# Second attention: output projection planned in two token halves, and the pacing of the value products

A Trainium2 kernel in raw Bass, reviewed for correctness before it was run.

## The reference

~~~python
import numpy as np
import jax
import jax.numpy as jnp
def _softmax(x, axis=-1):
    return jax.nn.softmax(x, axis=axis)
def _gelu(x):
    return jax.nn.gelu(x, approximate=True)
def _silu(x):
    return jax.nn.silu(x)
def _sigmoid(x):
    return jax.nn.sigmoid(x)
def _layernorm(x, axis=-1, eps=1e-05):
    m = jnp.mean(x, axis=axis, keepdims=True)
    v = jnp.var(x, axis=axis, keepdims=True)
    return (x - m) / jnp.sqrt(v + eps)
def _scatter_add(tgt, idx, src, axis=0):
    return tgt.at[idx].add(src)
def _segment_sum(src, seg, n):
    return jax.ops.segment_sum(src, seg, n)
kernel_name = 'mk_seq_postln_d2_jaxref_r8_8f329f'
def setup_inputs(seed: int=0):
    np.random.seed(seed)
    _w = jnp.asarray
    def _L0_attn_setup():
        import jax, jax.numpy as jnp
        import numpy as np
        B, N, E, H = (1, 512, 256, 16)
        D = E // H
        DEGREE = 4
        LN_EPS = 1e-05
        ROPE_BASE = 10000.0
        def rope_cos_sin(n, d):
            inv_freq = 1.0 / ROPE_BASE ** (jnp.arange(0, d, 2, dtype=jnp.float32) / d)
            t = jnp.arange(n, dtype=jnp.float32)[:, None] * inv_freq[None, :]
            return (jnp.cos(t), jnp.sin(t))
        def apply_rope(x, cos, sin):
            x1, x2 = jnp.split(x, 2, axis=-1)
            c = cos[None, :, None, :]
            s = sin[None, :, None, :]
            return jnp.concatenate([x1 * c - x2 * s, x1 * s + x2 * c], axis=-1)
        def layernorm(x, scale, bias, eps=LN_EPS):
            m = jnp.mean(x, axis=-1, keepdims=True)
            v = jnp.var(x, axis=-1, keepdims=True)
            return (x - m) * jax.lax.rsqrt(v + eps) * scale + bias
        def polynomial_attention(q, k, v, degree, is_causal):
            a = jnp.einsum('bhnd,bhmd->bhnm', q, k) ** degree
            if is_causal:
                a = jnp.tril(a)
            denom = jnp.sum(a, axis=-1, keepdims=True)
            return jnp.einsum('bhnm,bhmd->bhnd', a / denom, v)
        key = jax.random.key(seed)
        k0, k1, k2 = jax.random.split(key, 3)
        x = jax.random.normal(k0, (B, N, E), dtype=jnp.float32)
        w_qkv = jax.random.normal(k1, (E, 3 * E), dtype=jnp.float32) * (1.0 / np.sqrt(E))
        w_out = jax.random.normal(k2, (E, E), dtype=jnp.float32) * (1.0 / np.sqrt(E))
        ln_scale = jnp.ones((D,), dtype=jnp.float32)
        ln_bias = jnp.zeros((D,), dtype=jnp.float32)
        return {'x': x, 'w_qkv': w_qkv, 'w_out': w_out, 'ln_scale': ln_scale, 'ln_bias': ln_bias}
    _L0_attn_in = _L0_attn_setup()
    def _L0_ffn_setup():
        import jax, jax.numpy as jnp
        import numpy as np
        B, S, D, FF, E = (4, 256, 256, 1024, 2)
        key = jax.random.key(seed)
        k0, k1, k2, k3, k4 = jax.random.split(key, 5)
        s = 0.02
        return {'hidden_states': jax.random.normal(k0, (B, S, D), jnp.float32), 'gate_w': jax.random.normal(k1, (E, D), jnp.float32) * s, 'w_gate': jax.random.normal(k2, (E, FF, D), jnp.float32) * s, 'w_up': jax.random.normal(k3, (E, FF, D), jnp.float32) * s, 'w_down': jax.random.normal(k4, (E, D, FF), jnp.float32) * s}
    _L0_ffn_in = _L0_ffn_setup()
    def _L1_attn_setup():
        import jax, jax.numpy as jnp
        import numpy as np
        import math
        FRAME_SIZE = 72
        GAMMA = 0.5
        NUM_HEADS = 32
        def rotate_half(x):
            x1, x2 = jnp.split(x, 2, axis=-1)
            return jnp.concatenate([-x2, x1], axis=-1)
        def apply_rope(x, freqs):
            return x * jnp.cos(freqs) + rotate_half(x) * jnp.sin(freqs)
        def rope_freqs(length, dim):
            theta = 10000.0 ** (-jnp.arange(0, dim, 2, dtype=jnp.float32) / dim)
            f = jnp.arange(length, dtype=jnp.float32)[:, None] * theta[None, :]
            return jnp.concatenate([f, f], axis=-1)
        key = jax.random.key(seed)
        ks = jax.random.split(key, 9)
        B, T, C = (2, 256, 256)
        s = 0.02
        return {'hidden_states': jax.random.normal(ks[0], (B, T, C), jnp.float32), 'Wq': jax.random.normal(ks[1], (C, C), jnp.float32) * s, 'bq': jnp.zeros((C,), jnp.float32), 'Wk': jax.random.normal(ks[2], (C, C), jnp.float32) * s, 'bk': jnp.zeros((C,), jnp.float32), 'Wv': jax.random.normal(ks[3], (C, C), jnp.float32) * s, 'bv': jnp.zeros((C,), jnp.float32), 'Wo': jax.random.normal(ks[4], (C, C), jnp.float32) * s, 'bo': jnp.zeros((C,), jnp.float32)}
    _L1_attn_in = _L1_attn_setup()
    def _L1_ffn_setup():
        import jax, jax.numpy as jnp
        import numpy as np
        HID = 256
        N_EXP = 32
        F_EXP = 96
        TOP_K = 6
        F_SH = 192
        B, S = (1, 128)
        key = jax.random.key(seed)
        ks = jax.random.split(key, 8)
        s = 0.02
        return {'hidden_states': jax.random.normal(ks[0], (B, S, HID), dtype=jnp.float32), 'gate_w': jax.random.normal(ks[1], (HID, N_EXP), dtype=jnp.float32) * s, 'wg': jax.random.normal(ks[2], (N_EXP, HID, F_EXP), dtype=jnp.float32) * s, 'wu': jax.random.normal(ks[3], (N_EXP, HID, F_EXP), dtype=jnp.float32) * s, 'wd': jax.random.normal(ks[4], (N_EXP, F_EXP, HID), dtype=jnp.float32) * s, 'sg': jax.random.normal(ks[5], (HID, F_SH), dtype=jnp.float32) * s, 'su': jax.random.normal(ks[6], (HID, F_SH), dtype=jnp.float32) * s, 'sd': jax.random.normal(ks[7], (F_SH, HID), dtype=jnp.float32) * s}
    _L1_ffn_in = _L1_ffn_setup()
    _d = {'L0_attn_x': _L0_attn_in['x'], 'L0_attn_w_qkv': _L0_attn_in['w_qkv'], 'L0_attn_w_out': _L0_attn_in['w_out'], 'L0_attn_ln_scale': _L0_attn_in['ln_scale'], 'L0_attn_ln_bias': _L0_attn_in['ln_bias'], 'L0_ffn_gate_w': _L0_ffn_in['gate_w'], 'L0_ffn_w_gate': _L0_ffn_in['w_gate'], 'L0_ffn_w_up': _L0_ffn_in['w_up'], 'L0_ffn_w_down': _L0_ffn_in['w_down'], 'L1_attn_Wq': _L1_attn_in['Wq'], 'L1_attn_bq': _L1_attn_in['bq'], 'L1_attn_Wk': _L1_attn_in['Wk'], 'L1_attn_bk': _L1_attn_in['bk'], 'L1_attn_Wv': _L1_attn_in['Wv'], 'L1_attn_bv': _L1_attn_in['bv'], 'L1_attn_Wo': _L1_attn_in['Wo'], 'L1_attn_bo': _L1_attn_in['bo'], 'L1_ffn_gate_w': _L1_ffn_in['gate_w'], 'L1_ffn_wg': _L1_ffn_in['wg'], 'L1_ffn_wu': _L1_ffn_in['wu'], 'L1_ffn_wd': _L1_ffn_in['wd'], 'L1_ffn_sg': _L1_ffn_in['sg'], 'L1_ffn_su': _L1_ffn_in['su'], 'L1_ffn_sd': _L1_ffn_in['sd']}
    _x0 = _d['L0_attn_x']
    _d['L0_attn_x'] = jax.random.normal(jax.random.fold_in(jax.random.key(seed), 1), (2, 1024, 256), dtype=_x0.dtype)
    del _x0
    return _d
def reference(L0_attn_x, L0_attn_w_qkv, L0_attn_w_out, L0_attn_ln_scale, L0_attn_ln_bias, L0_ffn_gate_w, L0_ffn_w_gate, L0_ffn_w_up, L0_ffn_w_down, L1_attn_Wq, L1_attn_bq, L1_attn_Wk, L1_attn_bk, L1_attn_Wv, L1_attn_bv, L1_attn_Wo, L1_attn_bo, L1_ffn_gate_w, L1_ffn_wg, L1_ffn_wu, L1_ffn_wd, L1_ffn_sg, L1_ffn_su, L1_ffn_sd):
    def _L0_attn_ref(x, w_qkv, w_out, ln_scale, ln_bias):
        import jax, jax.numpy as jnp
        import numpy as np
        B, N, E, H = (1, 512, 256, 16)
        D = E // H
        DEGREE = 4
        LN_EPS = 1e-05
        ROPE_BASE = 10000.0
        def rope_cos_sin(n, d):
            inv_freq = 1.0 / ROPE_BASE ** (jnp.arange(0, d, 2, dtype=jnp.float32) / d)
            t = jnp.arange(n, dtype=jnp.float32)[:, None] * inv_freq[None, :]
            return (jnp.cos(t), jnp.sin(t))
        def apply_rope(x, cos, sin):
            x1, x2 = jnp.split(x, 2, axis=-1)
            c = cos[None, :, None, :]
            s = sin[None, :, None, :]
            return jnp.concatenate([x1 * c - x2 * s, x1 * s + x2 * c], axis=-1)
        def layernorm(x, scale, bias, eps=LN_EPS):
            m = jnp.mean(x, axis=-1, keepdims=True)
            v = jnp.var(x, axis=-1, keepdims=True)
            return (x - m) * jax.lax.rsqrt(v + eps) * scale + bias
        def polynomial_attention(q, k, v, degree, is_causal):
            a = jnp.einsum('bhnd,bhmd->bhnm', q, k) ** degree
            if is_causal:
                a = jnp.tril(a)
            denom = jnp.sum(a, axis=-1, keepdims=True)
            return jnp.einsum('bhnm,bhmd->bhnd', a / denom, v)
        b, n, e = x.shape
        proj = x @ w_qkv
        q, k, v = jnp.split(proj, 3, axis=-1)
        q = q.reshape(b, n, H, D)
        k = k.reshape(b, n, H, D)
        v = v.reshape(b, n, H, D)
        cos, sin = rope_cos_sin(n, D)
        q = apply_rope(q, cos, sin)
        k = apply_rope(k, cos, sin)
        q = q.transpose(0, 2, 1, 3)
        k = k.transpose(0, 2, 1, 3)
        v = v.transpose(0, 2, 1, 3)
        q = layernorm(q, ln_scale, ln_bias)
        k = layernorm(k, ln_scale, ln_bias)
        out = polynomial_attention(q, k, v, DEGREE, True)
        out = out.transpose(0, 2, 1, 3).reshape(b, n, e)
        out = out @ w_out
        return out
    def _L0_ffn_ref(hidden_states, gate_w, w_gate, w_up, w_down):
        import jax, jax.numpy as jnp
        import numpy as np
        B, S, D, FF, E = (4, 256, 256, 1024, 2)
        b, s, d = hidden_states.shape
        x = hidden_states.reshape(-1, d)
        logits = x @ gate_w.T
        probs = jax.nn.softmax(logits.astype(jnp.float32), axis=-1)
        sel = jnp.argmax(probs, axis=-1)
        top_w = jnp.take_along_axis(probs, sel[:, None], axis=-1)
        onehot = jax.nn.one_hot(sel, gate_w.shape[0], dtype=x.dtype)
        g = jnp.einsum('td,efd->etf', x, w_gate)
        u = jnp.einsum('td,efd->etf', x, w_up)
        h = jax.nn.silu(g) * u
        y = jnp.einsum('etf,edf->etd', h, w_down)
        out = jnp.einsum('etd,te->td', y, onehot * top_w)
        return out.reshape(b, s, d)
    def _L1_attn_ref(hidden_states, Wq, bq, Wk, bk, Wv, bv, Wo, bo):
        import jax, jax.numpy as jnp
        import numpy as np
        import math
        FRAME_SIZE = 72
        GAMMA = 0.5
        NUM_HEADS = 32
        def rotate_half(x):
            x1, x2 = jnp.split(x, 2, axis=-1)
            return jnp.concatenate([-x2, x1], axis=-1)
        def apply_rope(x, freqs):
            return x * jnp.cos(freqs) + rotate_half(x) * jnp.sin(freqs)
        def rope_freqs(length, dim):
            theta = 10000.0 ** (-jnp.arange(0, dim, 2, dtype=jnp.float32) / dim)
            f = jnp.arange(length, dtype=jnp.float32)[:, None] * theta[None, :]
            return jnp.concatenate([f, f], axis=-1)
        B, T, C = hidden_states.shape
        H = NUM_HEADS
        dh = C // H
        def split_heads(x):
            return x.reshape(B, T, H, dh).transpose(0, 2, 1, 3)
        q = split_heads(hidden_states @ Wq.T + bq)
        k = split_heads(hidden_states @ Wk.T + bk)
        v = split_heads(hidden_states @ Wv.T + bv)
        freqs_abs = rope_freqs(T, dh)[None, None]
        q = apply_rope(q, freqs_abs)
        k = apply_rope(k, freqs_abs)
        temporal_ids = jnp.floor((jnp.arange(T) // FRAME_SIZE).astype(jnp.float32) * GAMMA).astype(jnp.int32)
        n_temp = int(math.floor((T - 1) // FRAME_SIZE * GAMMA)) + 1
        freqs_temp = rope_freqs(n_temp, dh)[temporal_ids][None, None]
        q = apply_rope(q, freqs_temp)
        k = apply_rope(k, freqs_temp)
        scores = jnp.einsum('bhqd,bhkd->bhqk', q, k) / math.sqrt(dh)
        causal = jnp.tril(jnp.ones((T, T), dtype=bool))
        scores = jnp.where(causal[None, None], scores, -jnp.inf)
        weights = jax.nn.softmax(scores, axis=-1)
        out = jnp.einsum('bhqk,bhkd->bhqd', weights, v)
        out = out.transpose(0, 2, 1, 3).reshape(B, T, H * dh)
        return out @ Wo.T + bo
    def _L1_ffn_ref(hidden_states, gate_w, wg, wu, wd, sg, su, sd):
        import jax, jax.numpy as jnp
        import numpy as np
        HID = 256
        N_EXP = 32
        F_EXP = 96
        TOP_K = 6
        F_SH = 192
        B, S = (1, 128)
        orig_shape = hidden_states.shape
        x = hidden_states.reshape(-1, HID)
        scores = jax.nn.sigmoid(x @ gate_w)
        topk_w, topk_i = jax.lax.top_k(scores, TOP_K)
        topk_w = topk_w / (jnp.sum(topk_w, axis=-1, keepdims=True) + 1e-20)
        combine = jnp.sum(jax.nn.one_hot(topk_i, N_EXP, dtype=topk_w.dtype) * topk_w[..., None], axis=1)
        g = jnp.einsum('td,edf->tef', x, wg)
        u = jnp.einsum('td,edf->tef', x, wu)
        act = jax.nn.silu(g) * u
        routed = jnp.einsum('tef,efd,te->td', act, wd, combine)
        routed = routed.reshape(orig_shape)
        shared = jax.nn.silu(hidden_states @ sg) * (hidden_states @ su) @ sd
        return routed + shared
    x = L0_attn_x
    x = _layernorm(x + _L0_attn_ref(x, L0_attn_w_qkv, L0_attn_w_out, L0_attn_ln_scale, L0_attn_ln_bias), axis=-1)
    x = _layernorm(x + _L0_ffn_ref(x, L0_ffn_gate_w, L0_ffn_w_gate, L0_ffn_w_up, L0_ffn_w_down), axis=-1)
    x = _layernorm(x + _L1_attn_ref(x, L1_attn_Wq, L1_attn_bq, L1_attn_Wk, L1_attn_bk, L1_attn_Wv, L1_attn_bv, L1_attn_Wo, L1_attn_bo), axis=-1)
    x = _layernorm(x + _L1_ffn_ref(x, L1_ffn_gate_w, L1_ffn_wg, L1_ffn_wu, L1_ffn_wd, L1_ffn_sg, L1_ffn_su, L1_ffn_sd), axis=-1)
    return x
_drawn_inputs = setup_inputs
def setup_inputs(seed=0):
    import zlib
    import numpy as np
    out = dict(_drawn_inputs(seed))
    spreads = {'L0_attn_ln_scale': (1.0, 0.2),
     'L0_attn_ln_bias': (0.0, 0.281),
     'L1_attn_bq': (0.0, 0.8),
     'L1_attn_bk': (0.0, 0.8),
     'L1_attn_bv': (0.0, 0.1),
     'L1_attn_bo': (0.0, 0.1)}
    factors = {'L0_ffn_gate_w': 3.898,
     'L0_ffn_w_gate': 2.885,
     'L0_ffn_w_up': 2.851,
     'L0_ffn_w_down': 2.853,
     'L1_attn_Wq': 8.0,
     'L1_attn_Wk': 8.0,
     'L1_attn_Wv': 4.342,
     'L1_ffn_gate_w': 8.0,
     'L1_ffn_wg': 8.0,
     'L1_ffn_wu': 8.0,
     'L1_ffn_wd': 8.0,
     'L1_ffn_sg': 3.927,
     'L1_ffn_su': 3.859,
     'L1_ffn_sd': 3.86}
    for name, (base, spread) in spreads.items():
        noise = np.random.default_rng([zlib.crc32(name.encode()), seed]).standard_normal(out[name].shape)
        drawn = base * np.exp(spread * noise) if base else spread * noise
        out[name] = jnp.asarray(drawn.astype(out[name].dtype))
    for name, factor in factors.items():
        out[name] = (out[name] * factor).astype(out[name].dtype)
    return out
~~~

## The kernel before

This version passed the check below.

Parts that the change does not touch are left out, as marked.

~~~python
from contextlib import ExitStack
from itertools import count, zip_longest
import numpy as np
import concourse.bass as bass
from concourse import mybir
F32 = mybir.dt.float32
F32R = mybir.dt.float32r
BF16 = mybir.dt.bfloat16
I32 = mybir.dt.int32
ALU = mybir.AluOpType
ACT = mybir.ActivationFunctionType
X_AXIS = mybir.AxisListType.X
XY_AXES = mybir.AxisListType.XY
P = 128
BATCH, SEQ, CH = 2, 1024, 256
TILES = SEQ // P
HALF = TILES // 2
ALL_TILES = BATCH * TILES
KB = CH // P
BANK = 512
QCH = 512
EPS = 1e-5
ROOT_STEPS = ("product", "square", "less", "first", "product 2", "square 2", "less 2", "times 2", "plus 2", "root")
FIRST_ROOT = 0x5F1FFFF9
ROOT_A, ROOT_B = 0.703952253, 2.38924456
ROOT_SCALE = (0.375 * ROOT_A) ** -2
WEIGHTS_AHEAD = 2
MANY, WIDTH, SHARED = 32, 96, 192
GATED = 2 * WIDTH
PER_EXPERT = KB * GATED + CH
ROTATING = 6
TOP_K = 6
SLOTS = SEQ + P
SORTED_TILES = SLOTS // P
GROUP = 3
ROW = CH + 2 * MANY
MANY_TILES = BATCH * SEQ * TOP_K // P + MANY
PAIRS = MANY_TILES // 2
SURE_PAIRS = -((MANY * (P - 1) - SEQ * TOP_K) // P) // 2
FIRST_PAIRS = (SEQ * TOP_K // P + MANY) // 2
FIRST_ROW = MANY_TILES * P
PE_ADDS = (8, 10, 12, 14)
IDLE_PRODUCTS = 48
SHARED_BLOCKS = (("gate", "up"), ("gate",))
HALF_ROWS = slice(P // 2, P)
KEPT_BUSY = (8, 9, 10, 11, 12, 13, 14, 15)
PARTS = ((0, 0, TILES), (1, 0, HALF), (1, HALF, HALF))
MASKED = -1e30
EXP_SHIFT = -24.0
TURNED_ON_POOL = (4, 5)
DMA = 16
# ... lines 52 to 130 left out
class SortedExperts:
    KEPT = (
# ... lines 133 to 164 left out
class SparseExperts:
    KEPT = (
# ... lines 167 to 218 left out
MAX_PLANS = {
# ... lines 220 to 229 left out
FIRST_PLANS, LATER_PLANS = (3, 0, 1), (8, 9, 4, 5, 6, 7)
WITHOUT_MAXIMA = (6, 12)
PLAN_OF_STEP = (3, 0, 1, 8, 9, None, 4, 5, 6, 7)
MAX_BANK = 4
# ... lines 234 to 236 left out
FIRST_STEPS = ((0, 0), (0, 1), (0, 2), (1, 0), (1, 4), (1, 1), (1, 5), (1, 2), (1, 6), (1, 3))
RAISED_ON_ACT = ((1, 1, 2), (1, 2, 2), (1, 3, 0))
MIXED_STEPS = ((0, 0), (1, 0), (0, 1), (0, 2), (1, 1), (1, 4), (1, 5), (1, 2), (1, 6), (1, 3))
CUT_PLACES = (((2.5, 3, 3.5, 4, 5, 7.5), (4.5, 5, 7.6, 7.7, 8, 9.9)), ((0, 1, 2, 2.0, 4, 6.5), (4, 4.5, 6.6, 6.7, 7.5, 9.5)))
# ... lines 241 to 266 left out
def build_program(nc, ins, out):
    ctx = ExitStack()
    with ctx:
        def sb(name, shape, dt=F32, stack=ctx):
            return stack.enter_context(nc.sbuf_tensor(name, shape, dt))
        def signal(name, engine, step=1):
            return Signal(ctx.enter_context(nc.semaphore(name)), engine, step)
        psum = ctx.enter_context(nc.psum_tensor("psum", [P, 8 * BANK], F32))
        def pair_of_banks(slot, n=1024):
            return psum[:, slot * 1024:slot * 1024 + n]
        rows = sb("rows", [P, ALL_TILES, ROW])
# ... lines 278 to 319 left out
        sorted_x, sorted_y = ([nc.dram_tensor(f"{name}_{b}", (SLOTS, CH), F32, kind="Internal").ap() for b in range(BATCH)]
                              for name in ("sorted_x", "sorted_y"))
        many_x = nc.dram_tensor("many_x", (MANY_TILES * P, ROW), F32, kind="Internal").ap()
        results = nc.dram_tensor("results", (FIRST_ROW + BATCH * SEQ * TOP_K, CH), F32, kind="Internal").ap()
# ... lines 324 to 371 left out
        def walk(work_of):
# ... lines 373 to 438 left out
            def plan_attention(A, start, late=(), during=None, tail=(), amid=None):
                tail = list(tail)
                L, poly = A.layer, not A.softmax
                HG = A.group
# ... lines 443 to 481 left out
                for b in range(BATCH):
# ... lines 483 to 625 left out
                    due, o_turn, chunk_weighed, steps_done = [], {}, {}, count()
                    def weigh(entry):
                        quad, c, step, slot, ready, _ = entry
                        due.remove(entry)
# ... lines 630 to 647 left out
                    def weights(quad, c, step, maxima=((), ())):
# ... lines 649 to 681 left out
                        if keys[0][0] >= 4 * c and poly:
                            for key, _ in keys:
                                masked = mark(pool_raised, L, b, quad, c, step, "masked", key)
                            do("mask_weights", A=A, b=b, quad=quad, c=c, step=step, p_slot=p_slot, ready=tuple(ready))
                            ready = [masked]
                        n = next(steps_done)
                        due.append((quad, c, step, p_slot, tuple(ready), n))
                        weigh_due(n)
                    def normalize(quad, t0=0, t1=TILES):
                        for entry in [e for e in due if e[0] == quad and e[1] * 4 < t1]:
                            weigh(entry)
                        oc, _, o_ready = o_turn[quad]
                        pair, pair_free = pairs.take()
# ... lines 695 to 700 left out
                        do("normalize", A=A, b=b, quad=quad, t0=t0, t1=t1, oc=oc, o_ready=tuple(o_ready), pair=pair,
                           pair_free=pair_free, before=(*before, *late))
                        return done
                    out_turned = {}
                    def turn_out(c, ready):
                        cols = slice(c * 512, (c + 1) * 512)
                        out_turned[c] = plan_to_channels(("ao", L, b, c), [A.ao[:, 4 * c + i, :] for i in range(4)],
                                                         A.xt_hi[:, :, cols], A.xt_lo[:, :, cols], (ready,),
                                                         (latest["PE"],))
                    def project_out(c):
                        slot, slot_free = pairs.take()
                        g = 2 * b + c
                        mark(projected, L, b, "out", c)
                        done = mark(added, L, g)
                        pairs.give(slot, done)
                        do("project_out", A=A, b=b, c=c, slot=slot, slot_free=slot_free, turned_out=out_turned[c],
                           wo_ready=wo_ready, x_before=x_ready[g])
                        x_ready[g] = (done,)
                        norms_due.append(g)
                    def first_max(plan):
                        for unit in max_units((plan,)):
                            max_unit(0, unit)
                    for t in range(TILES + 2):
                        parts = [project(t)] if t < TILES else []
                        if poly:
                            parts += [spread(t - 1)] if 1 <= t <= TILES else []
                            parts += [scale(t - 2)] if 2 <= t else []
                        for _ in zip_longest(*parts):
                            pass
                        if tail:
                            tail.pop(0)()
                        if poly and t == HALF + 3:
                            for g in (0, 1):
                                cut(g, 0, HALF, hurry=True)
                                turn(g, 0, HALF)
                        if A.softmax and t == HALF + 1:
                            cut(0, 0, HALF, hurry=True)
                            turn(0, 0, HALF)
                        if A.softmax and HALF + 1 < t < TILES:
                            first_max(FIRST_PLANS[t - HALF - 2])
                    if A.softmax:
                        cut(0, HALF, TILES, hurry=True)
                        turn(0, HALF, TILES)
                        first_max(FIRST_PLANS[2])
                        cut_max(0, 0)
# ... lines 746 to 817 left out
            def plan_second_attention(A, start, late, w_ready, during, tail, amid):
# ... lines 819 to 944 left out
                def turn_max(G, half):
# ... lines 946 to 957 left out
                    do("turn_max", A=A, b=b, g=g, half=half, slot=slot, pair=pair, pair_free=pair_free, q_slot=q_slot,
                       q_free=q_free, before=start)
                due, o_turn, out_open, closed_for = [], {}, [True], [0]
                def keep_busy(n):
                    if out_open[0] is not None:
# ... lines 963 to 965 left out
                    closed_for[0] += 1
                def weigh():
                    G, c, step, part, slot, ready = due.pop(0)
                    b, quad = divmod(G, quads)
                    bank_free = o_free[0] if step == 0 and part == 0 else ()
                    done = mark(weighed, L, b, quad, c, step, part)
                    if part:
                        probs_ring.give(slot, done)
                    closes, oc, oc_free = part and step == len(key_steps(c)) - 1, None, ()
                    out_open[0] = None if closes else False
                    closed_for[0] = 0
                    if closes:
                        if c == 0:
                            o_turn[G] = (*oc_ring.take(), [])
                        oc, oc_free = o_turn[G][0:2]
                        o_out = mark(act_copied, "o", L, b, quad, c)
                        o_turn[G][2].append(o_out)
                        o_free[0] = (o_out,)
                    do("weigh", A=A, b=b, quad=quad, c=c, step=step, part=part, slot=slot, waits=(*ready, *bank_free),
                       first=step == 0 and part == 0, closes=closes, oc=oc, oc_free=oc_free)
                def weigh_due(half):
                    while due and len(due) > 2 * WEIGHTS_AHEAD - 1 - half + 2 * (due[0][1:4] == (0, 0, 0)):
                        weigh()
                def weights(G, c, step, maxima):
                    b, quad = divmod(G, quads)
                    keys, _ = key_steps(c)[step]
                    p_slot, p_free = probs_ring.take()
                    ready = []
                    for h0 in (0, 2):
                        slot, slot_free = pairs.take()
                        q_slot, _, q_ready = qt_at["max", G]
                        k_slot, _, k_ready = kt_at[G]
                        gone = mark(scored, L, b, quad, c, step, h0)
                        done = mark(exped, L, b, quad, c, step, h0)
                        pairs.give(slot, done)
                        ready.append(done)
                        if c == 1 and step == len(key_steps(c)) - 1 and h0:
                            kt_ring.give(k_slot, gone)
                            max_ring.give(q_slot, gone)
                        units = maxima[h0 // 2]
                        if G in KEPT_BUSY or (G and out_open[0] is None):
                            keep_busy(1)
                        do("scores", A=A, b=b, quad=quad, c=c, step=step, h0=h0, p_slot=p_slot, p_free=p_free, slot=slot,
                           slot_free=slot_free, q_slot=2 + q_slot, k_slot=k_slot, rows_ready=(q_ready[c], *k_ready),
                           qk_done=(), on_act=False, before=start, maxima=max_places(*units[0]) if units else None)
# ... lines 1011 to 1015 left out
                    if keys[0][0] >= 4 * c:
                        for key, _ in keys:
                            masked = mark(pool_raised, L, b, quad, c, step, "masked", key)
                        do("mask_weights", A=A, b=b, quad=quad, c=c, step=step, p_slot=p_slot, ready=tuple(ready))
                        ready = [masked]
                    due.extend((G, c, step, part, p_slot, tuple(ready)) for part in range(2))
                def normalize(G, t0=0, t1=TILES):
                    b, quad = divmod(G, quads)
                    while due and due[0][0] == G and due[0][1] * 4 < t1:
                        weigh()
                    oc, _, o_ready = o_turn[G]
                    pair, pair_free = pairs.take()
# ... lines 1028 to 1030 left out
                    mark(normalized, L, b, quad, t0, "reciprocal")
                    done = mark(normalized, L, b, quad, t0)
                    pairs.give(pair, done)
                    do("normalize", A=A, b=b, quad=quad, t0=t0, t1=t1, oc=oc, o_ready=tuple(o_ready), pair=pair,
                       pair_free=pair_free, before=(*start, *late))
                    return done
                out_turned, half_done, early = {}, {}, []
                def turn_out(b, c, k):
                    cols = slice(c * 512, (c + 1) * 512)
                    out_turned[b, c] = plan_half_to_channels(("ao", L, b, c), k, [A.ao[:, 4 * c + i, :] for i in range(4)],
                                                             A.xt_hi[:, :, cols], A.xt_lo[:, :, cols], (half_done[b, c],),
                                                             (latest["PE"],))
                def project_out(b, c):
                    slot, slot_free = pairs.take()
                    g = 2 * b + c
                    mark(projected, L, b, "out", c)
                    done = mark(added, L, g)
                    pairs.give(slot, done)
                    do("project_out", A=A, b=b, c=c, slot=slot, slot_free=slot_free, turned_out=out_turned[b, c],
                       wo_ready=wo_ready, x_before=x_ready[g])
                    x_ready[g] = (done,)
                    norms_due.append(g)
                def normalize_half(b, c):
                    half_done[b, c] = normalize((b + 1) * quads - 1, c * HALF, c * HALF + HALF)
                def bring_x(b, c):
                    xt_done[b, c] = x_to_channels(b, c, (latest["PE"],) if b else start)
                def bring_half_x(b, c, k):
                    cols = slice(c * 512, (c + 1) * 512)
                    xt_done[b, c] = plan_half_to_channels(("x", L, b, c), k, [x[:, b * TILES + 4 * c + i, :] for i in range(4)],
                                                          A.xt_hi[:, :, cols], A.xt_lo[:, :, cols], x_ready[2 * b + c],
                                                          (latest["PE"],))
                bring_x(0, 0)
                bring_x(0, 1)
                for t in range(HALF):
                    project(0, t)
                    gathers[t]()
                cut(0, 0, HALF, hurry=True)
                project(0, HALF)
                sums[0]()
                project(0, HALF + 1)
                turn(0, 0, HALF)
                moments[0]()
                project(0, HALF + 2)
                sums[1]()
                project(0, HALF + 3)
                units = max_units(FIRST_PLANS)
                for unit in units[0:2]:
                    max_unit(0, unit)
                cut(0, HALF, TILES, hurry=True)
                roots[0]()
                for unit in units[2:4]:
# ... lines 1082 to 1091 left out
                for G in range(last + 1):
                    b, quad = divmod(G, quads)
                    between = list(during(b, quad))
                    beside = [[] for _ in range(2 * len(PLAN_OF_STEP))]
                    if G == 0:
                        for n, unit in enumerate(max_units(LATER_PLANS)):
# ... lines 1098 to 1103 left out
                        between += [(0, lambda: cut_max(G, 1)), (2, lambda: turn_max(G, 1))]
                    if 0 < G < last:
                        for at, unit in zip((n for n in range(2 * len(PLAN_OF_STEP)) if n not in WITHOUT_MAXIMA), max_units()):
                            beside[at].append((G + 1, *unit))
                        between += [(2.8, lambda: cut_max(G + 1, 0)), (5, lambda: turn_max(G + 1, 0))]
                    if G + 2 <= last:
                        at = {quads - 3: 2.6, quads - 2: 4.2}.get(G, 3.5)
                        between += [(at, lambda: cut(G + 2)), (7.2, lambda: turn_q(G + 2)), (8.2, lambda: turn_k(G + 2))]
                    if quad:
                        between.append((2.5, lambda: normalize(G - 1)))
                    elif b:
                        between += [(1, lambda: normalize_half(0, 1)), (2, lambda: turn_out(0, 1, 0)), (2.8, lambda: turn_out(0, 1, 1)),
                                    (3.8, lambda: project_out(0, 1)),
                                    (6, norm)]
                    if (b, quad) == (1, 1):
                        between.append((4, norm))
                    if G == quads - 3:
                        between += [(1.2 + 1.1 * n, lambda n=n: bring_half_x(1, n // 2, n % 2)) for n in range(4)]
                        between += [(5.4 + 0.9 * t, lambda t=t: project(1, t)) for t in range(5)]
                    if G == quads - 2:
                        between += [(0.6 + 1.1 * (t - 5), lambda t=t: project(1, t)) for t in range(5, TILES)]
                    if quad == quads - 1:
                        between += [(5, lambda: normalize_half(1, 0)), (5.8, lambda: turn_out(1, 0, 0)), (6.2, lambda: turn_out(1, 0, 1)),
                                    (7, lambda: project_out(1, 0)),
                                    (7.1, lambda: early.extend(plan_norm(norms_due.pop(0)))), (7.5, lambda: early[0]()),
                                    (9, lambda: early[1]()), (9.1, lambda: early[2]())] if b else [
                                    (5.5, lambda: normalize_half(0, 0)), (6.8, lambda: turn_out(0, 0, 0)), (7.6, lambda: turn_out(0, 0, 1)), (8.5, lambda: project_out(0, 0))]
                    between.sort(key=lambda p: p[0])
                    for n, (c, step) in enumerate((c, step) for c in range(SEQ // QCH) for step in range(len(key_steps(c)))):
                        half_steps = weights(G, c, step, beside[2 * n:2 * n + 2])
                        for at in (n, n + 0.5):
                            while between and between[0][0] <= at:
                                between.pop(0)[1]()
                            next(half_steps, None)
                    for _, what in between:
                        what()
                ending = amid()
                next(ending)
                for _ in range(2):
                    weigh()
                next(ending)
                while due:
                    weigh()
                normalize_half(1, 1)
                next(ending)
                turn_out(1, 1, 0)
                turn_out(1, 1, 1)
                unwound = fence()
                next(ending)
                project_out(1, 1)
                laid_anew = fence()
                return laid_anew, unwound, [part for g in norms_due for part in plan_norm(g)]
            def plan_sorted_setup():
                loading(f"gw{sl}")
# ... lines 1158 to 1868 left out
            plan_sparse(free, unwound, norms)
        def scored_view(A, c, step, h0, p_slot, slot):
            w = key_steps(c)[step][1]
            view = pair_of_banks(slot).rearrange("p (h n) -> p h n", h=2)[:, :, 0:w]
            return view, A.probs[:, p_slot, h0:h0 + 2, 0:w]
        S, M = sorted0, sparse1
        sl, ml = S.layer, M.layer
        restart = S.zero.rearrange("p (e t) -> p e t", e=MANY)
        PIECES = [(name, half, e) for half in range(2) for name in ("gate", "up", "down") for e in range(2)]
# ... lines 1878 to 1889 left out
        def _(sync):
# ... lines 1891 to 1899 left out
            def attention_weights(A, free):
                L = A.layer
# ... lines 1902 to 1909 left out
            def attention_setup(A, start):
                L = A.layer
# ... lines 1912 to 1983 left out
            def sorted_down(b, i, out, **_):
                if out is None:
                    return
                slot, _ = out
                q.wait_ge(added, sl, "y", b, i)
                sync.dma_start(sorted_y[b][i * P:(i + 1) * P, :], S.y[:, slot, :]).then_inc(y_stored[slot].by(b, i), DMA)
            def store(c, ready):
# ... lines 1991 to 1999 left out
        def _(pe):
# ... lines 2001 to 2012 left out
            def project(A, b, t, slot, slot_free, xt_done, w_ready, **_):
# ... lines 2014 to 2026 left out
                if A.softmax:
                    q.wait_ge(pool_set, "bias", 5)
                    pe.matmul(psum[:, base:base + 512], ones[:], bias_rows[:, 0:512], start=False, stop=True)
                    inst = pe.matmul(psum[:, base + 512:base + 768], ones[:], bias_rows[:, 512:768],
                                     start=False, stop=True)
                inst.then_inc(projected.by(A.layer, b, t), 1)
            def turn_q(A, b, g, t0, t1, slot, q_cut, q_pair, q_pair_free, **_):
                for e in (*q_cut, *q_pair_free):
# ... lines 2035 to 2089 left out
            def keep_busy(n, opens, free):
# ... lines 2091 to 2094 left out
                for _ in range(n):
                    pe.matmul(psum[:, 7 * BANK:8 * BANK], causal_bf[:, 0:P], causal_bf[:], start=opens, stop=opens,
                              skip_group_check=True)
            def weigh(A, b, quad, c, step, part, slot, waits, first, closes, **_):
                bank = A.out_bank(c)
                for e in waits:
                    q.wait_ge(*e)
                whole = [(key, first_query(c, key), QCH, at) for key, at in key_steps(c)[step][0]]
                for key, q0, q1, at in whole if part is None else weigh_parts(c, step)[part]:
                    for h in range(4):
                        col = (4 * quad + h) * (A.d + 1)
                        inst = pe.matmul(psum[32 * h:32 * h + 32, bank + q0:bank + q1], A.v_of(b)[:, key, col:col + 32],
                                         A.probs[:, slot, h, at:at + q1 - q0], start=first, stop=bool(closes),
                                         skip_group_check=part is not None)
                inst.then_inc(weighed.by(A.layer, b, quad, c, step, part), 1)
            def normalize(A, b, quad, t0, t1, oc, o_ready, pair, pair_free, **_):
                for e in (*o_ready, *pair_free):
                    q.wait_ge(*e)
                transposes(pair_of_banks(pair), [A.o_cols[:, oc, t * P:(t + 1) * P] for t in range(t0, t1)]
                           ).then_inc(turned.by("o", A.layer, b, quad, t0), 1)
            def project_out(A, b, c, slot, slot_free, turned_out, wo_ready, **_):
                base = slot * 1024
                q.wait_ge(*turned_out)
                q.wait_ge(*wo_ready)
                for e in slot_free:
                    q.wait_ge(*e)
                for i in range(4):
                    dst = psum[:, base + i * CH:base + (i + 1) * CH]
                    tk = slice((4 * c + i) * P, (4 * c + i + 1) * P)
                    inst = products(pe, dst, [(A.xt_hi[:, k, tk], A.xt_lo[:, k, tk]) for k in range(KB)],
                                    [(A.wo_hi[:, k, :], A.wo_lo[:, k, :]) for k in range(KB)], last=not A.softmax)
                    if A.softmax:
                        inst = pe.matmul(dst, ones[:], bias_rows[:, 3 * CH:4 * CH], start=False, stop=True)
                inst.then_inc(projected.by(A.layer, b, "out", c), 1)
            def turn_tokens(name, b, t, at, ready, **_):
                for e in ready:
                    q.wait_ge(*e)
                transposes(psum[:, at:at + 512], [x[:, b * TILES + t + i, k * P:(k + 1) * P] for k in range(KB) for i in range(2)]
                           ).then_inc(turned.by(*name), 1)
            def many_logits(part, at, free, src, xt_done):
                _, t0, n = PARTS[part]
                q.wait_ge(loaded[f"gw{ml}"])
                for e in (*xt_done, *free):
                    q.wait_ge(*e)
                m = n * P // 4
                for k in range(KB):
# ... lines 2141 to 2268 left out
            def turn_group(b, g, slot, arrived, pair, pair_free, **_):
# ... lines 2270 to 2272 left out
                tiles = [S.xs[slot][:, i, k * P:(k + 1) * P] for k in range(KB) for i in range(GROUP)]
                transposes(pair_of_banks(pair), tiles).then_inc(turned.by("group", b, g), 1)
            def sorted_gates(b, i, half, slot, free, x_slot, x_done, w_ready, **_):
                if half == 0:
# ... lines 2277 to 2323 left out
        def _(act):
# ... lines 2325 to 2327 left out
            def weights_cut(A, free):
                L = A.layer
# ... lines 2330 to 2334 left out
            def to_channels(name, hi, free, slot, **_):
# ... lines 2336 to 2338 left out
                k, n = hi.shape[1:3]
                copy(hi, pair_of_banks(slot, k * n).rearrange("p (k n) -> p k n", k=k)).then_inc(act_cut.by(*name), 1)
            def project(A, b, t, slot, before, u_free, on_pool=False, **_):
                base = slot * 1024
                H = A.heads
                q.wait_ge(projected, A.layer, b, t)
                q.wait_ge(pool_set, "late v" if A.softmax and b else "v", A.layer)
                for e in before:
# ... lines 2347 to 2372 left out
            def turn_q(A, b, g, t0, t1, q_slot, q_free, q_pair, before, **_):
                cols, n = slice(t0 * P, t1 * P), (t1 - t0) * P
                q.wait_ge(turned, "q", A.layer, b, g, t0)
                for e in (*q_free, *before):
                    q.wait_ge(*e)
                copy(A.qt[:, q_slot, cols], pair_of_banks(q_pair, n)).then_inc(act_copied.by("qt", A.layer, b, g, t0), 1)
            def turn_k(A, b, g, t0, t1, k_pair, k_slot, k_free, **_):
                cols, n = slice(t0 * P, t1 * P), (t1 - t0) * P
                q.wait_ge(turned, "k", A.layer, b, g, t0)
                for e in k_free:
                    q.wait_ge(*e)
                copy(A.kt[:, k_slot, cols], pair_of_banks(k_pair, n)).then_inc(act_copied.by("kt", A.layer, b, g, t0), 1)
            def turn_max(A, b, g, half, pair, q_slot, q_free, before, **_):
                q.wait_ge(turned, "max", b, g, half)
                for e in (*q_free, *before):
                    q.wait_ge(*e)
                copy(A.qt[:, 2 + q_slot, half * 512:(half + 1) * 512], pair_of_banks(pair, 512)
                     ).then_inc(act_copied.by("max", b, g, half), 1)
            def scores(A, b, quad, c, step, h0, p_slot, p_free, slot, qk_done, on_act, **_):
                view, dst = scored_view(A, c, step, h0, p_slot, slot)
                q.wait_ge(scored, A.layer, b, quad, c, step, h0)
# ... lines 2394 to 2401 left out
                if on_act:
                    q.wait_ge(exped, A.layer, b, quad, c, step, h0)
                    act.activation(dst, dst, ACT.Square
                                   ).then_inc(exped.by(A.layer, b, quad, c, step, h0, "raised"), 1)
            def weigh(A, b, quad, c, step, part, closes, oc, oc_free, **_):
                if not closes:
                    return
# ... lines 2409 to 2509 left out
        def _(dve):
# ... lines 2511 to 2525 left out
            def weights_cut(A, **_):
                L = A.layer
# ... lines 2528 to 2536 left out
            def project(A, b, t, slot, before, u_free, on_pool=False, **_):
# ... lines 2538 to 2543 left out
                def table(tb, lo, hi):
                    return tb[:, t, :, lo:hi].unsqueeze(2).to_broadcast([P, 2, H, hi - lo])
                q.wait_ge(projected, L, b, t)
                q.wait_ge(loaded[f"sin{L}"])
                for e in (*before, *u_free):
# ... lines 2549 to 2638 left out
            def cut_max(A, b, g, half, **_):
                if half:
                    nm = A.neg_max[:, g % 2, 0, HALF:TILES, :]
                    q.wait_ge(max_known, b, g, LATER_PLANS[-1], 1)
                    dve.tensor_tensor(nm, nm, A.neg_max[:, g % 2, 1, HALF:TILES, :], ALU.min
                                      ).then_inc(max_known.by(b, g, "both"), 1)
            def scores(A, b, quad, c, step, h0, p_slot, slot, on_act, before, maxima, **_):
                if maxima:
                    max_unit(A, before, maxima)
                if A.softmax or on_act:
                    return
                view, dst = scored_view(A, c, step, h0, p_slot, slot)
                q.wait_ge(exped, A.layer, b, quad, c, step, h0)
                dve.tensor_tensor(dst, dst, dst, ALU.mult).then_inc(raised.by(A.layer, b, quad, c, step, h0), 1)
            def normalize(A, b, quad, t0, t1, pair, before, **_):
                d, n = A.d, t1 - t0
                o = pair_of_banks(pair, n * P).rearrange("p (t h e) -> p t h e", t=n, h=4)
                rcp = A.o_rcp[:, quad % 2, t0:t1].unsqueeze(3)
                q.wait_ge(turned, "o", A.layer, b, quad, t0)
                for e in before:
                    q.wait_ge(*e)
                dve.reciprocal(rcp, o[:, :, :, d:d + 1]).then_inc(normalized.by(A.layer, b, quad, t0, "reciprocal"), 1)
                q.wait_ge(normalized, A.layer, b, quad, t0, "reciprocal")
                dst = A.ao[:, t0:t1, quad * 4 * d:(quad + 1) * 4 * d].rearrange("p t (h e) -> p t h e", h=4)
                dve.tensor_tensor(dst, o[:, :, :, 0:d], rcp.to_broadcast([P, n, 4, d]), ALU.mult
                                  ).then_inc(normalized.by(A.layer, b, quad, t0), 1)
            def project_out(A, b, c, slot, x_before, **_):
                g = 2 * b + c
                xs = x[:, 4 * g:4 * g + 4, :]
                q.wait_ge(projected, A.layer, b, "out", c)
                for e in x_before:
                    q.wait_ge(*e)
                dve.tensor_tensor(xs, pair_of_banks(slot).rearrange("p (t n) -> p t n", t=4), xs, ALU.add
                                  ).then_inc(added.by(A.layer, g), 1)
            def norm_moments(g, names, ready, by_sqrt):
                t0, t1 = 4 * g, 4 * g + 4
                for e in ready:
                    q.wait_ge(*e)
                for t in range(t0, t1):
                    inst = dve.bn_stats(ln_stats[:, t, :], x[:, t, :])
                inst.then_inc(normed.by(*names[0]), 1)
                q.wait_ge(normed, *names[0])
                for t in range(t0, t1):
                    inst = dve.bn_aggr(ln_mean_var[:, t, :], ln_stats[:, t, :])
                inst.then_inc(normed.by(*names[1]), 1)
                q.wait_ge(normed, *names[1])
# ... lines 2685 to 2942 left out
            def shared_add(c, ready, free):
# ... lines 2944 to 2947 left out
                dve.tensor_tensor(beside(c), psum[:, 6 * BANK:8 * BANK].rearrange("p (t n) -> p t n", t=4),
                                  x[:, 4 * c:4 * c + 4, :], ALU.add).then_inc(added.by(ml, "shared", c), 1)
            def add_back(t, slot, arrived, on_pe):
                back, whole = M.back[slot], M.back[slot][:, 0, :]
                q.wait_ge(added, ml, "shared", t // 4)
                q.wait_ge(scattered[1], "many", TILES * TOP_K - 1)
                if on_pe:
# ... lines 2955 to 2957 left out
                else:
                    q.wait_ge(*arrived)
                    dve.tensor_tensor(back[:, 0:3, :], back[:, 0:3, :], back[:, 3:6, :], ALU.add
                                      ).then_inc(added.by(ml, "three", t), 1)
                    q.wait_ge(added, ml, "three", t)
                    dve.tensor_tensor(whole, whole, back[:, 1, :], ALU.add).then_inc(added.by(ml, "two", t), 1)
                    q.wait_ge(added, ml, "two", t)
                    dve.tensor_tensor(whole, whole, back[:, 2, :], ALU.add).then_inc(added.by(ml, "one", t), 1)
                    q.wait_ge(added, ml, "one", t)
                dve.tensor_tensor(x[:, t, :], whole, beside(t // 4)[:, t % 4, :], ALU.add
                                  ).then_inc(added.by(ml, "whole", t), 1)
            def piece_low(i, slot, on_pool):
                if on_pool:
# ... lines 2971 to 3050 left out
            def sorted_down(b, i, half, bank, out, **_):
# ... lines 3052 to 3055 left out
                dve.tensor_tensor(S.y[:, y_slot, :], psum[:, (6 + bank) * BANK:(6 + bank) * BANK + CH],
                                  S.y[:, y_slot, :], ALU.add).then_inc(added.by(sl, "y", b, i), 1)
            def combine(b, c, x_before):
                for e in x_before:
                    q.wait_ge(*e)
                for t in range(4 * c, 4 * c + 4):
                    q.wait_ge(gathered[t], b)
                    xs = x[:, b * TILES + t, :]
                    inst = dve.scalar_tensor_tensor(xs, S.y_back[:, t, :], S.coef[:, b, t:t + 1], xs, ALU.mult, ALU.add)
                inst.then_inc(added.by(sl, "back", 2 * b + c), 1)
            walk(dict(begin=begin, attention_setup=attention_setup, weights_cut=weights_cut, to_channels=to_channels,
                     project=project, rope_sum=rope_sum, head_mean=head_mean, head_centre=head_centre, head_spread=head_spread,
# ... lines 3068 to 3078 left out
        def _(pool):
# ... lines 3080 to 3082 left out
            def attention_setup(A, start, **_):
                L = A.layer
# ... lines 3085 to 3212 left out
            def norm_scale(g, names, by_sqrt):
# ... lines 3214 to 3219 left out
                inst.then_inc(pool_normed.by(*names[4]), 1)
            def mask_weights(A, b, quad, c, step, p_slot, ready):
                for e in ready:
                    q.wait_ge(*e)
# ... lines 3224 to 3321 left out
def kernel(**inputs):
# ... lines 3323 to 3352 left out
    for name, value in arrays.items():
        value = np.ascontiguousarray(value)
        feeds[f"in_{name}"] = value
        ins[name] = nc.dram_tensor(f"in_{name}", value.shape, mybir.dt.from_np(value.dtype),
                                   kind="ExternalInput").ap()
    out = nc.dram_tensor("out", (BATCH, SEQ, CH), F32, kind="ExternalOutput").ap()
# ... lines 3359 to 3362 left out
~~~

## The change

The output projection of a 512-token chunk in the second attention, the final `project_out(1, 1)` apart, is split into two pieces of two token tiles each. Each piece has its own PSUM pair slot, its own marks and its own place among the score steps, so the tensor engine's work and the vector engine's residual add come in smaller portions. The first attention keeps one piece and passes `t0=0, t1=HALF`. `weigh_due` now issues at most two value products per half step, spreading the burst that follows the opening of a head group, and an assertion checks that a probability slot is not taken while a value product that reads it is still pending.

~~~diff
--- before.py
+++ after.py
@@ -709,12 +709,12 @@
                                                          (latest["PE"],))
                     def project_out(c):
                         slot, slot_free = pairs.take()
                         g = 2 * b + c
-                        mark(projected, L, b, "out", c)
-                        done = mark(added, L, g)
+                        mark(projected, L, b, "out", c, 0)
+                        done = mark(added, L, g, 0)
                         pairs.give(slot, done)
-                        do("project_out", A=A, b=b, c=c, slot=slot, slot_free=slot_free, turned_out=out_turned[c],
+                        do("project_out", A=A, b=b, c=c, t0=0, t1=HALF, slot=slot, slot_free=slot_free, turned_out=out_turned[c],
                            wo_ready=wo_ready, x_before=x_ready[g])
                         x_ready[g] = (done,)
                         norms_due.append(g)
                     def first_max(plan):
@@ -983,14 +983,16 @@
                         o_free[0] = (o_out,)
                     do("weigh", A=A, b=b, quad=quad, c=c, step=step, part=part, slot=slot, waits=(*ready, *bank_free),
                        first=step == 0 and part == 0, closes=closes, oc=oc, oc_free=oc_free)
                 def weigh_due(half):
-                    while due and len(due) > 2 * WEIGHTS_AHEAD - 1 - half + 2 * (due[0][1:4] == (0, 0, 0)):
-                        weigh()
+                    for _ in range(2):
+                        if due and len(due) > 2 * WEIGHTS_AHEAD - 1 - half + 2 * (due[0][1:4] == (0, 0, 0)):
+                            weigh()
                 def weights(G, c, step, maxima):
                     b, quad = divmod(G, quads)
                     keys, _ = key_steps(c)[step]
                     p_slot, p_free = probs_ring.take()
+                    assert all(entry[4] != p_slot for entry in due)
                     ready = []
                     for h0 in (0, 2):
                         slot, slot_free = pairs.take()
                         q_slot, _, q_ready = qt_at["max", G]
@@ -1039,18 +1041,19 @@
                     cols = slice(c * 512, (c + 1) * 512)
                     out_turned[b, c] = plan_half_to_channels(("ao", L, b, c), k, [A.ao[:, 4 * c + i, :] for i in range(4)],
                                                              A.xt_hi[:, :, cols], A.xt_lo[:, :, cols], (half_done[b, c],),
                                                              (latest["PE"],))
-                def project_out(b, c):
+                def project_out(b, c, t0=0, t1=HALF):
                     slot, slot_free = pairs.take()
                     g = 2 * b + c
-                    mark(projected, L, b, "out", c)
-                    done = mark(added, L, g)
+                    mark(projected, L, b, "out", c, t0)
+                    done = mark(added, L, g, t0)
                     pairs.give(slot, done)
-                    do("project_out", A=A, b=b, c=c, slot=slot, slot_free=slot_free, turned_out=out_turned[b, c],
+                    do("project_out", A=A, b=b, c=c, t0=t0, t1=t1, slot=slot, slot_free=slot_free, turned_out=out_turned[b, c],
                        wo_ready=wo_ready, x_before=x_ready[g])
-                    x_ready[g] = (done,)
-                    norms_due.append(g)
+                    if t1 == HALF:
+                        x_ready[g] = (done,)
+                        norms_due.append(g)
                 def normalize_half(b, c):
                     half_done[b, c] = normalize((b + 1) * quads - 1, c * HALF, c * HALF + HALF)
                 def bring_x(b, c):
                     xt_done[b, c] = x_to_channels(b, c, (latest["PE"],) if b else start)
@@ -1112,9 +1115,9 @@
                     if quad:
                         between.append((2.5, lambda: normalize(G - 1)))
                     elif b:
                         between += [(1, lambda: normalize_half(0, 1)), (2, lambda: turn_out(0, 1, 0)), (2.8, lambda: turn_out(0, 1, 1)),
-                                    (3.8, lambda: project_out(0, 1)),
+                                    (3.8, lambda: project_out(0, 1, 0, 2)), (4.8, lambda: project_out(0, 1, 2)),
                                     (6, norm)]
                     if (b, quad) == (1, 1):
                         between.append((4, norm))
                     if G == quads - 3:
@@ -1123,12 +1126,12 @@
                     if G == quads - 2:
                         between += [(0.6 + 1.1 * (t - 5), lambda t=t: project(1, t)) for t in range(5, TILES)]
                     if quad == quads - 1:
                         between += [(5, lambda: normalize_half(1, 0)), (5.8, lambda: turn_out(1, 0, 0)), (6.2, lambda: turn_out(1, 0, 1)),
-                                    (7, lambda: project_out(1, 0)),
+                                    (6.8, lambda: project_out(1, 0, 0, 2)), (7.05, lambda: project_out(1, 0, 2)),
                                     (7.1, lambda: early.extend(plan_norm(norms_due.pop(0)))), (7.5, lambda: early[0]()),
                                     (9, lambda: early[1]()), (9.1, lambda: early[2]())] if b else [
-                                    (5.5, lambda: normalize_half(0, 0)), (6.8, lambda: turn_out(0, 0, 0)), (7.6, lambda: turn_out(0, 0, 1)), (8.5, lambda: project_out(0, 0))]
+                                    (5.5, lambda: normalize_half(0, 0)), (6.8, lambda: turn_out(0, 0, 0)), (7.6, lambda: turn_out(0, 0, 1)), (8.3, lambda: project_out(0, 0, 0, 2)), (9.3, lambda: project_out(0, 0, 2))]
                     between.sort(key=lambda p: p[0])
                     for n, (c, step) in enumerate((c, step) for c in range(SEQ // QCH) for step in range(len(key_steps(c)))):
                         half_steps = weights(G, c, step, beside[2 * n:2 * n + 2])
                         for at in (n, n + 0.5):
@@ -2111,22 +2114,22 @@
                 for e in (*o_ready, *pair_free):
                     q.wait_ge(*e)
                 transposes(pair_of_banks(pair), [A.o_cols[:, oc, t * P:(t + 1) * P] for t in range(t0, t1)]
                            ).then_inc(turned.by("o", A.layer, b, quad, t0), 1)
-            def project_out(A, b, c, slot, slot_free, turned_out, wo_ready, **_):
+            def project_out(A, b, c, t0, t1, slot, slot_free, turned_out, wo_ready, **_):
                 base = slot * 1024
                 q.wait_ge(*turned_out)
                 q.wait_ge(*wo_ready)
                 for e in slot_free:
                     q.wait_ge(*e)
-                for i in range(4):
-                    dst = psum[:, base + i * CH:base + (i + 1) * CH]
+                for i in range(t0, t1):
+                    dst = psum[:, base + (i - t0) * CH:base + (i - t0 + 1) * CH]
                     tk = slice((4 * c + i) * P, (4 * c + i + 1) * P)
                     inst = products(pe, dst, [(A.xt_hi[:, k, tk], A.xt_lo[:, k, tk]) for k in range(KB)],
                                     [(A.wo_hi[:, k, :], A.wo_lo[:, k, :]) for k in range(KB)], last=not A.softmax)
                     if A.softmax:
                         inst = pe.matmul(dst, ones[:], bias_rows[:, 3 * CH:4 * CH], start=False, stop=True)
-                inst.then_inc(projected.by(A.layer, b, "out", c), 1)
+                inst.then_inc(projected.by(A.layer, b, "out", c, t0), 1)
             def turn_tokens(name, b, t, at, ready, **_):
                 for e in ready:
                     q.wait_ge(*e)
                 transposes(psum[:, at:at + 512], [x[:, b * TILES + t + i, k * P:(k + 1) * P] for k in range(KB) for i in range(2)]
@@ -2661,16 +2664,16 @@
                 q.wait_ge(normalized, A.layer, b, quad, t0, "reciprocal")
                 dst = A.ao[:, t0:t1, quad * 4 * d:(quad + 1) * 4 * d].rearrange("p t (h e) -> p t h e", h=4)
                 dve.tensor_tensor(dst, o[:, :, :, 0:d], rcp.to_broadcast([P, n, 4, d]), ALU.mult
                                   ).then_inc(normalized.by(A.layer, b, quad, t0), 1)
-            def project_out(A, b, c, slot, x_before, **_):
+            def project_out(A, b, c, t0, t1, slot, x_before, **_):
                 g = 2 * b + c
-                xs = x[:, 4 * g:4 * g + 4, :]
-                q.wait_ge(projected, A.layer, b, "out", c)
+                xs = x[:, 4 * g + t0:4 * g + t1, :]
+                q.wait_ge(projected, A.layer, b, "out", c, t0)
                 for e in x_before:
                     q.wait_ge(*e)
-                dve.tensor_tensor(xs, pair_of_banks(slot).rearrange("p (t n) -> p t n", t=4), xs, ALU.add
-                                  ).then_inc(added.by(A.layer, g), 1)
+                dve.tensor_tensor(xs, pair_of_banks(slot, (t1 - t0) * CH).rearrange("p (t n) -> p t n", t=t1 - t0), xs, ALU.add
+                                  ).then_inc(added.by(A.layer, g, t0), 1)
             def norm_moments(g, names, ready, by_sqrt):
                 t0, t1 = 4 * g, 4 * g + 4
                 for e in ready:
                     q.wait_ge(*e)
~~~

## The check

The check is the build for the chip, then a run in the instruction-level simulator with its race detector on. The run must end, and the outputs must be finite and agree with the reference within bounds. The ways it can end:

A. it passes
B. a data race: two accesses to the same memory (SBUF, PSUM or DRAM) that nothing orders, a PSUM bank conflict among them
C. a semaphore race: a wait that different increments can meet, or an increment or clear that is not ordered with a wait and can change what the wait sees
D. deadlock or hang: instructions wait on each other for ever, whether the build finds the cycle, the simulator stops, or the run times out
E. NaN or inf turns up in an output or on the way
F. wrong values: finite, but they differ from the reference by more than the check allows
G. a read of memory that was never written or still holds another tile's data, or an access out of bounds
H. the build refuses the kernel: no space, an operand or instruction that the hardware rules do not allow, or a check of the builder such as low-precision accumulation
I. the chip stops the program with an error

## The review, before the run

**Pacing of the value products (least trusted).** `weigh_due` may leave work behind that the old `while` drained, and `probs_ring` depends on that drain. The lines that call it are not shown. The `half` argument and the loop `for h0 in (0, 2)` imply two calls per step.

- The threshold is 3 for half 0 and 2 for half 1, plus 2 when `due[0][1:4] == (0, 0, 0)`.
- Steady state: a step starts with 4 entries, goes to 3, then 2, and appends 2. The cap never acts.
- Group opening: when `(0, 0, 0)` reaches the head, one step weighs nothing, because 4 > 5 and 4 > 4 both fail. It ends with 6 entries.
- Old next step: 6 to 3 in half 0, then 3 to 2. New next step: 6 to 4, then 4 to 2. Both append to 4.
- In G = 8, `normalize_half(0, 1)` drains the old group at step 1. The queue still runs 2, 4, 6 and then drains to 2.

The queue length at every `probs_ring.take()` is therefore the same as before, at most three slots pending. The new assertion reads `entry[4]`, which is the slot in `(G, c, step, part, slot, ready)`, and it should hold because the earlier version ran with the same occupancy. The order of weighs is unchanged, so `first`, `closes` and `o_free` come out the same. One weigh moves half a step, inside a chunk that is already open.

**Marks against increments.** `mark(projected, L, b, "out", c, t0)` meets `projected.by(A.layer, b, "out", c, t0)`, and `mark(added, L, g, t0)` meets `added.by(A.layer, g, t0)`. Each piece has one mark and one increment on each signal, in plan order. The first attention uses 0 in both. No visible wait still names the old `(L, g)` key; consumers use the event in `x_ready`. A hidden literal use would break the build.

**Residual x.** The pieces write tiles `4*g + t0` to `4*g + t1`, namely 0–1 and 2–3, which are disjoint. Both wait for the old `x_ready[g]`, which is replaced only under `if t1 == HALF`. The norm waits for the second piece's `added` value. That value follows the first piece's increment on the same vector-engine signal, so it covers both writes.

**PSUM.** A half piece writes `base + (i - t0) * CH`, which is 512 fp32 and so the first bank of its pair. The vector engine reads `pair_of_banks(slot, (t1 - t0) * CH)`, the same 512 columns. Each piece waits for its own `slot_free` and gives the slot back with its own `done`. The unused second bank is ordered through the same chain. Two completed groups share the bank, and a later start clears written-bits but not data, as the Trainium skill's "PSUM — Partial Sum Buffer" states. The bias matmul closes each group before the next opens.

**Operands.** The token slice still uses the full `i`, so piece two reads tiles 2 and 3 of `xt_hi` and `xt_lo`. Every piece follows both `turn_out` calls: 2.8 before 3.8 and 4.8; 7.6 before 8.3 and 9.3; 6.2 before 6.8 and 7.05. Batch 0's columns are next overwritten in G = 15 or at the ending, behind `latest["PE"]`.

**Norm queue.** In G = 15 the second piece at 7.05 appends to `norms_due` before the pop at 7.1. In G = 7 the piece at 9.3 runs before the last half step, and group 0's norm comes at 6 in G = 8. Group 1 is appended at 4.8 and popped in the next quad. No pop meets an empty list or the wrong group.

**Deadlock.** New waits point at earlier plan entries, or from the vector engine to the tensor engine within one entry. Slots are taken and given back in the same call, so the ring cannot run dry.

**Slot rotation.** Three extra `pairs.take()` calls can shift which slot later users get. Visible users carry the slot and its free events as arguments. Code in `amid()` that assumed a fixed slot would be exposed, but nothing shown does that.

**Numerics.** Products, bias and the add per element are unchanged.

A 88%, B 4%, C 1%, D 2%, E 0.5%, F 1%, G 0.5%, H 2.5%, I 0.5%

Forecast: A

## The result

The version passed the check. It also gave the right result on a Trainium2 chip.

## Why

The version passed the simulator check with the race detector on, and it gave the right result on a Trainium2 chip. The variants named below as slips were not run.

**Residual tiles.** Each piece of a split projection adds into `x[:, 4 * g + t0:4 * g + t1, :]`, tiles 0–1 and then 2–3 of the group, so the two vector instructions write disjoint rows. Both wait for the old `x_before`, because `x_ready[g]` is replaced only under `if t1 == HALF`. The same condition guards `norms_due.append(g)`, so a group is queued for its norm once, after both pieces are planned. The recorded event is the second piece's `added`, which follows the first piece's increment on the same vector-engine signal. Appending for both pieces would have queued the group twice, and a pop placed between the two pieces would then have planned a norm on half-added rows.

**PSUM and operand indices.** The destination counts from the start of the piece, `base + (i - t0) * CH`, while the token slice keeps the full tile number, `(4 * c + i) * P`. The vector engine reads `pair_of_banks(slot, (t1 - t0) * CH)`, which is 512 columns for a half piece. Writer and reader therefore name the same 512 columns. Dropping `- t0` in the destination would have put the second piece in columns 512–1023, which its reader never touches. Putting `- t0` into `tk` would have projected tiles 0 and 1 twice. The first slip would make the vector engine add what an earlier user of the slot left there; the second would add finite but wrong sums.

**Slot reuse.** Each piece takes its own slot, waits for `slot_free`, and gives the slot back with its own `done`. The next user is ordered after this piece's add, and through it after the earlier readers, including readers of the second bank that a half piece leaves alone.

**Keys.** The plan marks `(L, b, "out", c, t0)` and `(L, g, t0)`; the engines use `projected.by(A.layer, b, "out", c, t0)` and `added.by(A.layer, g, t0)`. The first attention passes 0 and `HALF`, and the final `project_out(1, 1)` takes the defaults, so each has one mark and one increment as before.

**Order in the plan.** In G = 15 the second piece stands at 7.05 and the pop of `norms_due` at 7.1, both reached at the half step 7.5. A second piece placed after the pop would have left that group's entry missing when it was wanted. In G = 7 the piece at 9.3 falls due at 9.5, inside the last step. All pieces come after both `turn_out` calls of their chunk.

**Pacing.** With two `weigh_due` calls per step, the visible thresholds let the queue grow to 6 entries when `(0, 0, 0)` is at its head. The old loop then went 6 to 3 to 2. The cap of two gives 6 to 4 to 2, so both versions end the step with the same queue and append to 4. The order of weighs does not change, and the first weigh has already opened the bank, so `out_open` and the filler products in `keep_busy` see the same open or closed state. The assertion on `p_slot` held, since the build completed.

**Not settled.** The call sites of `weigh_due`, the length of `probs_ring`, the body of `norm` and the code behind `amid()` are not printed, so the queue trace and the norm order rest partly on inference. No run leaves out one part of the change, and no timing is shown, so nothing tells whether the split or the cap gained anything.

## On a chip

When two engines meet in one PSUM bank and quadrant, the hardware neither arbitrates nor stalls, as the Trainium skill's "PSUM — Partial Sum Buffer" states. The check counts such a conflict as a data race, and the version passed with the race detector on. Here the code orders each piece through `slot_free`, `projected` and `added`, and the version did give the right result on a Trainium2 chip.

## The review in hindsight

The forecast was right. Two steps decided it. The first was the trace "Old next step: 6 to 3 in half 0, then 3 to 2. New next step: 6 to 4, then 4 to 2", which shows that the cap leaves no extra probability slot pending when the next one is taken. The second was the pairing of `(i - t0) * CH` with `pair_of_banks(slot, (t1 - t0) * CH)`, together with `x_ready[g]` changing only under `if t1 == HALF`.

One step claims more than the printed code gives. "No pop meets an empty list or the wrong group" takes for granted that `norm` pops one group from the front of `norms_due`, but its body is not printed. Only the pop at 7.1 is visible.

The review also did not name `keep_busy`, although its choice to run depends on when weighs are planned, and its `opens` flag, set in lines not printed, may depend on it too. The remark that the moved weigh falls "inside a chunk that is already open" is the fact that closes that point.

## What to carry to other kernels

When one unit of work is split into pieces that each have their own buffer but read one whole source, check three things separately: the destination index counts from the start of the piece, the source index does not, and the completion event that others wait for covers every piece. Here the last piece's event does, because one engine increments one signal for the pieces in order; for pieces that finish on different engines or as separate DMAs, what the consumer waits for must cover every one of them. Check that marks and increments carry the same new key on every engine and in every caller, including callers that do not split. When a drain loop gets a cap, trace the queue through its largest burst with numbers, and compare the length at each point where a buffer is taken.
